# A change to a kernel

A Trainium2 kernel in raw Bass. Each change is traced through the code before it is run; then its result is given, and at the end why.

## The kernel

This version passes the check below. Parts that the changes do not touch are left out, as marked.

~~~python
from contextlib import ExitStack
import concourse.bass as bass
from concourse import mybir
F32 = mybir.dt.float32
I32 = mybir.dt.int32
BF16 = mybir.dt.bfloat16
U8 = mybir.dt.uint8
ALU = mybir.AluOpType
ACT = mybir.ActivationFunctionType
AX = mybir.AxisListType.X
P = 128
N, E, D = 6250, 106250, 128
HID = 64
HEADS, HEAD = 4, 32
BT = 4
BE = BT * P
SLOTS = 4
DEEP = 8
KEPT = 3
SET_UP = 32
TILES = -(-E // (P * BT * SLOTS)) * BT * SLOTS
BATCHES = TILES // BT
EP = TILES * P
GT = SLOTS * BT
GE = GT * P
GROUPS = TILES // GT
NT = -(-N // P)
NP = NT * P
NB = -(-NT // BT)
NSLOTS = 3
COMBS = 7
FAR = -3.0e38
EPS = 1e-5
W3 = D + HEADS
# ... lines 35 to 40 stand in the diff
    if isinstance(n, int) and n < depth:
        return
    eng.wait_ge(sem, n - depth + 1)
def landed(eng, sems, k, r, dmas=1):
    eng.wait_ge(sems[k], 16 * dmas * (r + 1))
# ... lines 46 to 49 left out
def pipeline(eng, count, slots, stages, first=0):
    lag_max = max(lag for lag, _ in stages)
    head = -(-(lag_max + slots) // slots)
    base, rounds = first // slots, count // slots
# ... lines 54 to 69 left out
class Phase:
    def __init__(self, nc, name):
        self.nc, self.name, self.sems, self.ctx = nc, name, [], ExitStack()
    def __enter__(self):
        return self
    def sb(self, name, shape, dtype=F32):
        return self.ctx.enter_context(self.nc.sbuf_tensor(f"{self.name}_{name}", shape, dtype))
    def ps(self, name, shape=(P, BE), dtype=F32):
        return self.ctx.enter_context(self.nc.psum_tensor(f"{self.name}_{name}", list(shape), dtype))
    def sem(self, name):
        s = self.nc.alloc_semaphore(name=f"{self.name}_{name}")
        self.sems.append(s)
        return s
    def slot_sems(self, name, count):
        return [self.sem(f"{name}{k}") for k in range(count)]
    def block(self):
        return self.ctx.enter_context(self.nc.Block(no_gpsimd_drain=True))
# ... lines 87 to 90 left out
class Chain:
    def __init__(self, eng, sem, per=0):
        self.eng, self.sem, self.per, self.j, self.n = eng, sem, per, 0, 0
    def item(self, n):
        assert self.j in (0, self.per), (self.j, self.per)
        self.n, self.j = n, 0
    def __call__(self, ins):
        self.j += 1
        ins.then_inc(self.sem, 1)
        self.eng.wait_ge(self.sem, self.n * self.per + self.j)
def rows(tile):
    return tile.rearrange("p a b -> p (a b)")
def cols(t):
    return slice(t * P, (t + 1) * P)
def build(nc, d, out):
    with ExitStack() as ctx:
        def sb(name, shape, dtype=F32):
            return ctx.enter_context(nc.sbuf_tensor(name, shape, dtype))
        def dram(name, shape, dtype=F32):
            return nc.dram_tensor(name, shape, dtype, kind="Internal").ap()
        g = {}
        g["ident"] = sb("ident", [P, P])
# ... lines 113 to 116 left out
        g["first"] = sb("first", [P, NT], I32)
        g["has"] = sb("has", [P, NT])
        g["mean"] = sb("mean", [P, NT])
# ... lines 120 to 135 left out
        g["tab"] = dram("tab", [NP, D])
        g["tab_h"] = dram("tab_h", [NP, W2])
# ... lines 138 to 143 stand in the diff
        g["dst2"] = dram("dst2", [2, EP], BF16)
        g["open"] = dram("open", [2, TILES], BF16)
        g["head_of"] = sb("head_of", [P, -(-TILES // P)], I32)
        g["last3"] = sb("last3", [P, NT], I32)
        g["dinv"] = sb("dinv", [P, NT])
# ... lines 149 to 156 stand in the diff
            for name, shape, dtype in (("ew", [P, TILES], F32), ("kept_low", [P, KEPT * (BATCHES // SLOTS), BE], U8), ("lane", [P, 1], F32),
                                       ("row", [P, HIGH], BF16), ("high", [P, TILES], F32)):
# ... lines 159 to 165 left out
class Setup:
    def __init__(self, ph, d, g):
        self.d, self.g = d, g
        self.dst = [ph.sb(f"dst{j}", [P, TILES], I32) for j in range(3)]
# ... lines 170 to 172 left out
        self.heads, self.tails = ph.sb("heads", [1, TILES], I32), ph.sb("tails", [1, TILES + 1], I32)
# ... lines 174 to 181 left out
        self.loads = [
            (w["W0x"][:, :], d["L0_gnn_weight"][0:D, :]), (w["W0a"][:, :], d["L0_gnn_weight"][D:2 * D, :]),
            (max_in[:, 0:D], d["L1_gnn_W1"][0:D, :]), (max_in[:, D:2 * D], d["L1_gnn_W1"][D:2 * D, :]),
            (wide["W1w"][:, :], d["L1_gnn_W1"][2 * D:2 * D + 1, :].to_broadcast([P, D])),
            (w["W2"][:, :], d["L1_gnn_W2"]),
            (w["U1x"][:, :], d["L1_gnn_U1"][0:D, :]), (w["U1a"][:, :], d["L1_gnn_U1"][D:2 * D, :]),
# ... lines 188 to 205 left out
    def sync_first(self, sp):
        d, chunk = self.d, lambda a: a.rearrange("(p i) -> p i", p=P)
        sp.dma_start(self.g["src"][:, :], d["src"]).then_inc(self.s_src, 16)
        for j in range(3):
            sp.dma_start(self.dst[j][:, :], chunk(d["dst"][j:j + EP])).then_inc(self.s_dst, 16)
        sp.dma_start(self.src[:, :], chunk(d["src_row"])).then_inc(self.s_dst, 16)
        sp.dma_start(self.heads[:, :], d["dst_lane"][0:1, :]).then_inc(self.s_rim, 16)
        sp.dma_start(self.tails[:, 1:TILES + 1], d["dst_lane"][P - 1:P, :]).then_inc(self.s_rim, 16)
        sp.dma_start(self.tails[:, 0:1], d["dst"][0:1].rearrange("(a n) -> a n", a=1)).then_inc(self.s_rim, 16)
# ... lines 215 to 239 left out
        for to, a in self.loads:
# ... lines 241 to 245 left out
    def tensor_first(self, pe, pX):
        g = self.g
        pe.wait_ge(self.s_id, 2)
        pe.wait_ge(self.s_x, 16)
        for n in range(NB):
            room(pe, self.s_tc, n, 2)
            for t in tiles_of(n):
                m = pe.transpose(pX[n % 2][:, cols(t - n * BT)], g["x"][:, t, :], g["ident"][:, :])
            m.then_inc(self.s_tp, 1)
        pe.wait_ge(self.s_tc, NB)
    def pool_first(self, gp):
        ident = self.g["ident"]
        gp.memset(ident[:, :], 0.0).then_inc(self.s_id, 1)
        gp.wait_ge(self.s_id, 1)
        gp.affine_select(out=ident[:, :], in_=ident[:, :], compare_op=ALU.not_equal, fill=1.0, base=0,
                         pattern=[[-1, P]], channel_multiplier=1).then_inc(self.s_id, 1)
    def vector_first(self, v):
        g, dst, far, half_i, halves, opens = self.g, self.dst, self.far, self.half_i, self.halves, self.opens
        link = Chain(v, self.s_link)
# ... lines 265 to 273 left out
        v.tensor_copy(self.low[:, :], self.src[:, :]).then_inc(self.s_mask, 1)
        link(v.tensor_scalar(half_i[0][:, :], dst[1][:, :], LO, None, ALU.arith_shift_right))
        v.tensor_copy(halves[0][:, :], half_i[0][:, :]).then_inc(self.s_mask, 1)
        link(v.tensor_scalar(half_i[1][:, :], dst[1][:, :], P - 1, None, ALU.bitwise_and))
        v.tensor_copy(halves[1][:, :], half_i[1][:, :]).then_inc(self.s_mask, 1)
        v.wait_ge(self.s_rim, 48)
        v.tensor_tensor(opens[:, 0, :], self.heads[:, :], self.tails[:, 0:TILES], ALU.not_equal)
# ... lines 281 to 286 stand in the diff
    HOTS = 4
    def __init__(self, ph, d, g):
        self.d, self.g = d, g
        self.dst, self.work = (ph.sb(n, [P, TILES], I32) for n in ("dst", "dwork"))
        self.low, self.high = g["dlow"], g["dhigh"]
        self.row_i, self.row = ph.sb("row_i", [P, P], I32), ph.ps("row", (P, BE))
        self.hot_low = [ph.sb(f"hotl{k}", [P, self.HT, P], BF16) for k in range(self.HOTS)]
        self.hot_high = [ph.sb(f"hoth{k}", [P, self.HT, HIGH], BF16) for k in range(self.HOTS)]
# ... lines 295 to 316 stand in the diff
    def sync_stage(self, sp):
        seed = self.g["seed"].rearrange("(p t) f -> p t f", p=P)
        def fill(n, k, r):
            if k % SLOTS == 0:
# ... lines 321 to 333 stand in the diff
        v.tensor_scalar(self.dst[:, :], self.dst[:, :], P - 1, None, ALU.bitwise_and).then_inc(self.s_made, 1)
        v.wait_ge(self.s_made, 5)
        v.tensor_copy(self.high[:, :], self.work[:, :]).then_inc(self.s_made, 1)
        v.tensor_copy(self.low[:, :], self.dst[:, :]).then_inc(self.s_made, 1)
        v.wait_ge(self.s_made, 7)
    def vector_stage(self, v):
        def hot(n, k, r):
            room(v, self.s_hist, n, self.HOTS)
            h, m = k % self.HOTS, self.HT
            v.tensor_tensor(self.hot_low[h][:, :, :], self.row[:, 0:P].unsqueeze(1).to_broadcast([P, m, P]),
                            self.low[:, bass.ds(n * m, m)].unsqueeze(2).to_broadcast([P, m, P]), ALU.is_equal)
            v.tensor_tensor(self.hot_high[h][:, :, :], self.row[:, 0:HIGH].unsqueeze(1).to_broadcast([P, m, HIGH]),
                            self.high[:, bass.ds(n * m, m)].unsqueeze(2).to_broadcast([P, m, HIGH]), ALU.is_equal).then_inc(self.s_hot, 1)
        return hot
# ... lines 348 to 350 left out
    def tensor_stage(self, pe):
        def count(n, k, r):
            need(pe, self.s_hot, n)
            h = k % self.HOTS
            for t in range(self.HT):
                m = pe.matmul(self.p_count[:, 0:HIGH], self.hot_low[h][:, t, :], self.hot_high[h][:, t, :],
                              start=False, stop=False, skip_group_check=True)
            m.then_inc(self.s_hist, 1)
        return count
    def tensor_after(self, pe):
        pe.matmul(self.p_count[:, 0:HIGH], self.nought[:, :], self.nought[:, 0:HIGH], start=False, stop=True, skip_group_check=True).then_inc(self.s_tail, 1)
        pe.wait_ge(self.s_count, 1)
# ... lines 363 to 371 stand in the diff
        v.wait_ge(self.s_tail, 1)
        v.tensor_copy(self.count[:, :], self.p_count[:, 0:HIGH]).then_inc(self.s_count, 1)
        v.wait_ge(self.s_tail, 2)
        v.tensor_tensor_scan(self.upto[:, :], self.unit[0:HIGH, :], self.p_turn[0:HIGH, 0:P], 0.0, ALU.mult, ALU.add).then_inc(self.s_cum, 1)
        v.wait_ge(self.s_tail, 3)
        link(v.tensor_copy(self.before[:, :], self.p_turn[0:HIGH, P:P + 1]))
        v.tensor_scalar(self.upto[:, :], self.upto[:, :], self.before[:, 0:1], None, ALU.add).then_inc(self.s_off, 1)
# ... lines 379 to 384 left out
        v.wait_ge(self.s_tail, 4)
        link(v.tensor_copy(a[:, :], self.p_turn[:, 2 * P:2 * P + HIGH]))
# ... lines 387 to 392 stand in the diff
        link(v.tensor_scalar(a[:, :], a[:, :], -1.0, 0.0, ALU.add, ALU.max))
        link(v.tensor_copy(self.last_i[:, :], a[:, :]))
# ... lines 395 to 406 left out
        link(v.tensor_tensor(a[:, :], a[:, :], g["has"][:, :], ALU.mult))
        link(v.tensor_scalar(a[:, :], a[:, :], float(EP), None, ALU.add))
        link(v.tensor_copy(g["first"][:, :], a[:, :]))
def edge_buffers(ph, width, depth=DEEP):
    gath = [ph.sb(f"gath{k}", [P, BT, width]) for k in range(depth)]
    return gath, ph.slot_sems("gath", depth), ph.sem("go")
def gatherer(gp, g, table, gath, s_gath, s_go, s_free, pace, s_copied=None):
    depth = len(gath)
    for n in range(BATCHES):
# ... lines 416 to 420 left out
        for t in range(BT):
# ... lines 422 to 425 left out
            gp.indirect_dma_start(out=gath[k][:, t, :], out_offset=None, in_=table,
                                  in_offset=bass.IndirectOffsetOnAxis(ap=g["src"][:, tile:tile + 1], axis=0)).then_inc(s_gath[k], 16)
def short(k, r):
    return k % SLOTS, r * (DEEP // SLOTS) + k // SLOTS
def on_short(f):
    return lambda n, k, r: f(n, *short(k, r))
def start_of(acc, n, k):
    return 0.0 if isinstance(n, int) and n == 0 else acc[(k - 1) % len(acc)][:, BE - 1:BE]
# ... lines 434 to 461 stand in the diff
        def _(gp):
            setup.pool_first(gp)
            beside.pool_before(gp)
            gp.wait_ge(setup.s_src, 16)
# ... lines 466 to 481 stand in the diff
                    room(pe, s_added, n, 1)
# ... lines 483 to 495 stand in the diff
                    need(v, s_own, n)
# ... lines 497 to 508 stand in the diff
        room(pe, s_back, n, 2)
        for t in range(BT):
# ... lines 511 to 525 stand in the diff
        eng.dma_start(run[:, bass.ds(n * BT, BT), :], back[k][:, :, :]).then_inc(s_out[k], 16)
    return store
def copy_rows(act, back, pB, s_ret, s_back, s_out):
    def copy(n, k, r):
        need(act, s_ret, n)
        stored(act, s_out, k, r)
        act.activation(rows(back[k][:, :, :]), pB[k % 2][:, :], ACT.Copy).then_inc(s_back, 1)
    return copy
def all_stored(eng, s_out):
    for k in range(len(s_out)):
        eng.wait_ge(s_out[k], 16 * BATCHES // len(s_out))
def edges_conv(nc, g, ew):
    with Phase(nc, "L2") as ph:
        slot = lambda name, shape, dtype=F32: [ph.sb(f"{name}{k}", shape, dtype) for k in range(SLOTS)]
        mask, low = [ph.sb(f"mask{k}", [P, SLOTS * BE], U8) for k in range(DEEP // SLOTS)], [ph.sb(f"low{k}", [P, BE], BF16) for k in range(2)]
        sent, scaled, back = (slot(n, [P, BT, D]) for n in ("sent", "scaled", "back"))
        acc, hot_low, off_high = slot("acc", [P, BE]), slot("hotl", [P, BE], BF16), slot("offh", [P, BT, HIGH])
        scale, total = slot("scale", [P, BT]), slot("total", [P, BT])
        part = [ph.sb(f"part{k}", [P, BT, HIGH]) for k in range(2)]
        kept_low, lane, row, high = g["kept_low"], g["lane"], g["row"], g["high"]
        pT = [ph.ps(f"pT{k}") for k in range(2)]
        pB = [ph.ps(f"pB{k}") for k in range(2)]
        pL = [ph.ps(f"pL{k}") for k in range(2)]
        s_hotl, s_offh, s_look, s_part, s_scale, s_turn, s_scan, s_ret, s_back, s_sum, s_mgo, s_hotk, s_gated = (ph.sem(n) for n in
            ("hotl", "offh", "look", "part", "scale", "turn", "scan", "ret", "back", "sum", "mgo", "hotk", "gated"))
        s_sent, s_out = (ph.slot_sems(n, SLOTS) for n in ("sent", "out"))
        s_low = ph.slot_sems("low", DEEP // SLOTS)
        s_mask = ph.slot_sems("mask", DEEP // SLOTS)
        run = g["run"].rearrange("(p t) f -> p t f", p=P)
        table = g["sent"].rearrange("(p t) f -> p t f", p=P)
# ... lines 556 to 603 left out
            def turn(n, k, r):
                need(pe, s_scale, n)
                room(pe, s_scan, n, 2)
                for t in range(BT):
                    m = pe.transpose(pT[k % 2][:, cols(t)], scaled[k][:, t, :], g["ident"][:, :])
                m.then_inc(s_turn, 1)
# ... lines 610 to 626 left out
            def scan(n, k, r):
                need(v, s_turn, n)
                landed(v, s_mask, k // SLOTS, r)
                room(v, s_ret, n, SLOTS)
                room(v, s_scan, n, 1)
                v.tensor_tensor_scan(acc[k % SLOTS][:, :], mask[k // SLOTS][:, in_group(k)], pT[k % 2][:, :],
                                     start_of(acc, n, k), ALU.mult, ALU.add).then_inc(s_scan, 1)
# ... lines 634 to 644 left out
def in_group(k):
    return slice(k % SLOTS * BE, (k % SLOTS + 1) * BE)
def group_load(sp, table, mask, s_mask, s_free, s_mgo):
    lanes = mask[0].shape[0]
    def load(n, k, r):
        if k % SLOTS == 0:
            room(sp, s_free, n + SLOTS - 1, DEEP)
            sp.sem_inc(s_mgo, 1)
            sp.dma_start(mask[k // SLOTS][:, :], table[bass.ds(n * BE, GE)].unsqueeze(0).to_broadcast([lanes, GE])).then_inc(s_mask[k // SLOTS], 16)
    return load
# ... lines 655 to 657 left out
        gath, s_gath, s_go = edge_buffers(ph, D)
        slot = lambda name, width=BE, dtype=F32: [ph.sb(f"{name}{k}", [P, width], dtype) for k in range(SLOTS)]
# ... lines 660 to 662 left out
        seed, sent, dest, pre, hid, acc = (slot(n) for n in ("seed", "sent", "dest", "pre", "hid", "acc"))
        back = [ph.sb(f"back{k}", [P, BT, D]) for k in range(SLOTS)]
        pA = [ph.ps(f"pA{k}") for k in range(2)]
        pS = [ph.ps(f"pS{k}") for k in range(2)]
        pM = [ph.ps(f"pM{k}") for k in range(2)]
        pB = [ph.ps(f"pB{k}") for k in range(2)]
        s_wt, s_sent, s_turn, s_turns, s_dest, s_pre, s_hid, s_msg, s_max, s_ret, s_back = (ph.sem(n) for n in
            ("wt", "sent", "turn", "turns", "dest", "pre", "hid", "msg", "max", "ret", "back"))
        s_seed, s_out = (ph.slot_sems(n, SLOTS) for n in ("seed", "out"))
        s_same = ph.slot_sems("same", 2)
        s_own, s_kept, s_mgo, s_far, s_fresh = (ph.sem(n) for n in ("own", "kept", "mgo", "far", "fresh"))
        run = g["run"].rearrange("(p t) f -> p t f", p=P)
# ... lines 675 to 701 left out
            def turn(n, k, r):
                need(pe, s_sent, n)
                room(pe, s_pre, n, 2)
                for t in range(BT):
                    m = pe.transpose(pA[k % 2][:, cols(t)], sent[k][:, cols(t)], g["ident"][:, :])
                m.then_inc(s_turn, 1)
# ... lines 708 to 765 left out
def edges_gate(nc, g, ew):
    w = g["w"]
    H = slice(0, HID)
    ONE = 3 * HIGH
    with Phase(nc, "L2a") as ph:
        gath, s_gath, s_go = edge_buffers(ph, W2)
        slot = lambda name, width=BE, dtype=F32, p=HID: [ph.sb(f"{name}{k}", [p, width], dtype) for k in range(SLOTS)]
# ... lines 773 to 779 left out
        nought = ph.sb("nought", [P, ONE], BF16)
        row_i, lane_i, work = ph.sb("row_i", [P, P], I32), ph.sb("lane_i", [P, 1], I32), ph.sb("work", [P, TILES], I32)
        deg, left = ph.sb("deg", [P, NT]), ph.sb("left", [P, HIGH])
        pA = [ph.ps(f"pA{k}") for k in range(2)]
# ... lines 784 to 786 left out
        row, mark_high = pG[:, 0:P], pG[:, P:P + BT * HIGH].rearrange("p (t h) -> p t h", t=BT)
        s_turn, s_turns, s_dest, s_pre, s_hid, s_dot, s_z, s_tgo, s_ew, s_iota, s_row, s_link, s_parts, s_hot, s_hist, s_deg, s_high, s_split = (
            ph.sem(n) for n in ("turn", "turns", "dest", "pre", "hid", "dot", "z", "tgo", "ew", "iota", "row", "link", "parts", "hot", "hist", "deg",
                                "high", "split"))
        s_same, s_seed = ph.slot_sems("same", 2), ph.slot_sems("seed", SLOTS)
        s_aside, s_kept, s_prep, s_mgo = ph.slot_sems("aside", DEEP), ph.sem("kept"), ph.sem("prep"), ph.sem("mgo")
# ... lines 793 to 834 left out
            def count(n, k, r):
                need(pe, s_hot, n)
                for t in range(BT):
                    m = pe.matmul(pH[:, 0:ONE], hot_low[k % SLOTS][:, t, :], hot_part[k % SLOTS][:, t, :, :].rearrange("p j h -> p (j h)"),
                                  start=False, stop=False, skip_group_check=True)
                m.then_inc(s_hist, 1)
# ... lines 841 to 850 left out
            v.tensor_copy(g["row"][:, :], row_i[:, 0:HIGH])
# ... lines 852 to 925 left out
GROW = GT * HEADS
# ... lines 927 to 935 left out
        gath, s_gath, s_go = edge_buffers(ph, 2 * D, LONG)
        slot = lambda name, shape, dtype=F32, c=2: [ph.sb(f"{name}{k}", shape, dtype) for k in range(c)]
# ... lines 938 to 941 left out
        back = slot("back", [P, BT, W3], F32, SLOTS)
# ... lines 943 to 951 left out
        lane_i, lane = ph.sb("lane_i", [P, TILES], I32), ph.sb("lane", [P, TILES])
# ... lines 953 to 956 left out
        row = ph.sb("row", [GROW, 2])
        pD, pG, pP, pF = (ph.ps(n) for n in ("pD", "pG", "pP", "pF"))
        pQ, pR = [ph.ps(f"pQ{k}") for k in range(2)], [ph.ps(f"pR{k}") for k in range(2)]
# ... lines 960 to 963 left out
        s_pair, s_seed, s_out = (ph.slot_sems(n, SLOTS) for n in ("pair", "seed", "out"))
        s_mask, s_fout, s_rim = (ph.slot_sems(n, 2) for n in ("mask", "fout", "rim"))
        run = g["run3"][0:EP, :].rearrange("(p t) f -> p t f", p=P)
        seeds = g["seed"].rearrange("(p t) f -> p t f", p=P)
        tiled = lambda a: a.rearrange("p (t f) -> p t f", t=BT)
# ... lines 969 to 1206 left out
def steps(count, slots, stages):
    for s in range(count + max(lag for lag, _ in stages)):
        for lag, f in stages:
            n = s - lag
            if 0 <= n < count:
                f(n, n % slots, n // slots)
# ... lines 1213 to 1216 left out
def nodes(nc, g, layer, out):
    w, wide = g["w"], g["wide"]
    last_layer = layer == 3
    width = W3 if last_layer else D
    table = g["run3"] if last_layer else g["run"]
    index = g["last3"] if last_layer else g["last"]
    with Phase(nc, f"N{layer}") as ph:
        if last_layer:
            nodes_out(nc, ph, g, out, table, index)
        else:
            nodes_on(nc, ph, g, layer, table, index)
def fetch_rows(gp, index, table, got, s_got, s_go):
    for n in range(NB):
        for tile in tiles_of(n):
            gp.indirect_dma_start(out=got[:, tile, :], out_offset=None, in_=table,
                                  in_offset=bass.IndirectOffsetOnAxis(ap=index[:, tile:tile + 1], axis=0)).then_inc(s_got[n], 16)
# ... lines 1233 to 1251 left out
def nodes_on(nc, ph, g, layer, table, index):
# ... lines 1253 to 1256 left out
    seed_at = {0: D, 1: W2, 2: 2 * D}[layer]
    to, tw = {0: (g["tab"], D), 1: (g["tab_h"], W2), 2: (g["tab_kv"], 2 * D)}[layer]
# ... lines 1259 to 1271 stand in the diff
        part, base = (slot(n, [P, BT, D]) for n in ("part", "base"))
        square, weight = ph.sb("square", [P, NT]), ph.sb("weight", [P, NT])
        w_skip, junk = ph.sb("w_skip", [P, D]), ph.sb("junk", [P, BT, D])
    pA, pU, pX = (ph.ps(n) for n in ("pA", "pU", "pX"))
    pY = ph.ps("pY")
    pT = [ph.ps(f"pT{j}") for j in range(ring)]
    (s_go, s_gz, s_agg, s_turn, s_aT, s_u, s_uT, s_y, s_sum, s_var, s_std, s_inv, s_xn, s_turnx, s_xnT, s_tab, s_comb, s_link, s_eps, s_part,
     s_pad, s_cgo, s_pre, s_plus, s_root, s_kept) = (ph.sem(n) for n in ("go", "gz", "agg", "turn", "aT", "u", "uT", "y", "sum", "var", "std", "inv", "xn", "turnx", "xnT", "tab",
                                         "comb", "link", "eps", "part", "pad", "cgo", "pre", "plus", "root", "kept"))
    s_got = ph.slot_sems("got", NB)
    s_own = ph.slot_sems("own", NB if layer == 2 else 0)
# ... lines 1283 to 1288 left out
    span = lambda n: slice(n * BT, n * BT + len(tiles_of(n)))
    flat = lambda n: slice(n * BE, n * BE + len(tiles_of(n)) * P)
    count = lambda n: len(tiles_of(n))
    over = lambda a, m: a.unsqueeze(2).to_broadcast([P, m, D])
    tiled = lambda a, m: a.unsqueeze(1).to_broadcast([P, m, D])
    def scattered(n):
# ... lines 1295 to 1301 stand in the diff
            for tile in tiles_of(n):
                gp.indirect_dma_start(out=g["seed"], out_offset=bass.IndirectOffsetOnAxis(ap=g["first"][:, tile:tile + 1], axis=0),
# ... lines 1304 to 1311 left out
    def _(sp):
        def store(n, k, r):
            sp.wait_ge(s_comb, bank_at(n) + banks(n))
            sp.dma_start(by_tile(to)[:, span(n), :], comb[k][:, 0:count(n), 0:tw]).then_inc(s_tout[k], 16)
            if layer == 2:
                sp.dma_start(by_tile(g["tab_q"])[:, span(n), :], comb[k][:, 0:count(n), seed_at:seed_at + D]).then_inc(s_tout[k], 16)
        if layer == 2:
            for n in range(NB):
                sp.dma_start(own_rows[:, span(n), :], by_tile(g["tab_h"])[:, span(n), HID:W2]).then_inc(s_own[n], 16)
        steps(NB, COMBS, [(0, store)])
        for n in range(NB - COMBS, NB):
# ... lines 1323 to 1328 stand in the diff
            for t in range(count(n)):
                m = pe.transpose(pA[:, cols(t)], agg[k][:, t, :], g["ident"][:, :])
            m.then_inc(s_turn, 1)
        def hidden(n, k, r):
            need(pe, s_aT, n)
            room(pe, s_pre, n, 1)
            pe.matmul(pU[:, 0:count(n) * P], w["U1a"][:, :], aT[k][:, 0:count(n) * P], start=True, stop=True).then_inc(s_u, 1)
        def result(n, k, r):
# ... lines 1337 to 1344 stand in the diff
                    m = pe.matmul(pY[:, cols(t)], uT[k][:, cols(t)], w["U2"][:, :], start=True, stop=True)
            m.then_inc(s_y, 1)
        def turn_new(n, k, r):
# ... lines 1348 to 1352 left out
        def tables(n, k, r):
            need(pe, s_xnT, n)
            for j in range(banks(n)):
                if n >= 1:
                    pe.wait_ge(s_comb, bank_at(n - 1) + j + 1)
                for t in range(j * per, min((j + 1) * per, count(n))):
                    first = (t - j * per) * fw
                    m = pe.matmul(pT[j][:, first:first + fw], g["xT"][:, cols(n * BT + t)], follow[:, :], start=True, stop=True)
                m.then_inc(s_tab, 1)
        def root_rows(n, k, r):
            room(pe, s_kept, n, 2)
# ... lines 1364 to 1370 stand in the diff
    def _(v):
        link = Chain(v, s_link)
# ... lines 1373 to 1376 left out
        if layer == 2:
            link(v.tensor_tensor(weight[:, :], g["dinv"][:, :], g["has"][:, :], ALU.mult))
            link(v.tensor_tensor(w_skip[:, :], wide["beta"][:, D:2 * D], wide["beta"][:, 2 * D:3 * D], ALU.subtract))
# ... lines 1380 to 1391 stand in the diff
        def add_own(n, k, r):
            need(v, s_u, n)
            room(v, s_uT, n, NSLOTS)
            m = count(n) * P
            v.tensor_tensor(u[k][:, 0:m], pU[:, 0:m], g["xT"][:, flat(n)], ALU.add).then_inc(s_pre, 1)
        def gather_up(n, k, r):
            m = count(n)
            mine = y[k][:, 0:m, :]
            if layer < 2:
                if layer == 1:
# ... lines 1402 to 1408 stand in the diff
                link(v.tensor_tensor(base[k][:, 0:m, :], g["x"][:, span(n), :], part[k][:, 0:m, :], ALU.add))
                v.wait_ge(s_got[n], 16 * m)
                for t in range(m):
                    tile = n * BT + t
                    ins = v.scalar_tensor_tensor(y[k][:, t, :], got[:, tile, :], weight[:, tile:tile + 1], base[k][:, t, :], ALU.mult, ALU.add)
            ins.then_inc(s_sum, 1)
# ... lines 1415 to 1477 left out
OUT_RUNS = [0, 4, *range(12, NT - 12, 8), NT - 7, NT - 3, NT]
def nodes_out(nc, ph, g, out, table, index):
    wide = g["wide"]
    RUNS, MOST = len(OUT_RUNS) - 1, 8
# ... lines 1482 to 1518 left out
        def add(n, k, r):
            need(pe, s_part, n)
            room(pe, s_sum, n, 2)
            for j in range(0, count(n), BT):
                m = min(BT, count(n) - j)
                mine = pY[n % 2][j // BT][:, 0:m * P]
                pe.matmul(mine, g["ident"][:, :], rows(y[k][:, j:j + m, :]), start=True, stop=False)
                a = pe.matmul(mine, g["ident"][:, :], rows(g["x"][:, OUT_RUNS[n] + j:OUT_RUNS[n] + j + m, :]), start=False, stop=True)
            a.then_inc(s_both, 1)
# ... lines 1528 to 1612 left out
~~~

## The check

Each version is built for the chip and then run in the instruction-level simulator with its race detector on. The run must end, and the outputs must be finite and agree with the reference within bounds. A version can fail by a data race, a semaphore race, a deadlock, NaN or inf, wrong values, a read of memory that it has not written, or a refusal by the build. The simulator fills memory that was never written with NaN and refuses most reads of bytes that still belong to an earlier tile.

## Change 1, to the kernel above

~~~diff
--- before.py
+++ after.py
@@ -35,6 +35,9 @@
 W2 = HID + D
 LO = 7
 HIGH = NP // P
+RANK_ROWS = 104
+RANK_TILES = TILES // RANK_ROWS
+RANKS = NP + BE
 def need(eng, sem, n):
     eng.wait_ge(sem, n + 1)
 def room(eng, sem, n, depth):
@@ -138,6 +141,8 @@
         g["low"] = dram("low", [EP], BF16)
         g["low8"] = dram("low8", [EP], U8)
         g["same8"] = dram("same8", [EP], U8)
+        g["batch_base"], g["tile_off"] = dram("batch_base", [BATCHES], I32), dram("tile_off", [TILES], I32)
+        g["place_row"] = dram("place_row", [NP], U8)
         g["sent"] = dram("sent", [EP, D])
         g["tab_kv"] = dram("tab_kv", [NP, 2 * D])
         g["tab_q"] = dram("tab_q", [NP, D])
@@ -149,8 +154,11 @@
         g["dinv_low"] = sb("dinv_low", [P, 3, HIGH], BF16)
         with ExitStack() as early:
             g["xT"] = early.enter_context(nc.sbuf_tensor("xT_early", [P, NT * P], F32))
-            edges_sum(nc, d, g)
-            nodes(nc, g, 0, out)
+            with ExitStack() as first:
+                for name, shape, dtype in (("sums", [P, RANKS], F32), ("node_base", [1, NT], I32), ("place", [P, NP], U8), ("lane1", [P, 1], F32)):
+                    g[name] = first.enter_context(nc.sbuf_tensor("f_" + name, shape, dtype))
+                edges_sum(nc, d, g)
+                nodes(nc, g, 0, out)
             edges_max(nc, d, g)
             nodes(nc, g, 1, out)
         with ExitStack() as both:
@@ -281,6 +289,61 @@
         link(v.tensor_tensor(opens[:, 1, :], self.heads[:, :], self.tails[:, 1:TILES + 1], ALU.not_equal))
         link(v.tensor_scalar(opens[:, :, :], opens[:, :, :], FAR, None, ALU.mult))
         v.tensor_tensor(opens[:, 1, :], opens[:, 1, :], opens[:, 0, :], ALU.min).then_inc(self.s_open, 1)
+class Ranks:
+    def __init__(self, ph, d, g):
+        self.d, self.g = d, g
+        rows_of = lambda n: ph.sb(n, [RANK_ROWS, RANK_TILES * P], I32)
+        self.now, self.prev = rows_of("rnow"), rows_of("rprev")
+        long = RANK_TILES * P
+        self.mark, self.cum = g["sums"][0:RANK_ROWS, 0:long], g["sums"][0:RANK_ROWS, long:2 * long]
+        self.before, self.base = ph.sb("rbefore", [RANK_ROWS, 1]), ph.sb("rbase", [RANK_ROWS, 2, RANK_TILES])
+        self.base_i = ph.sb("rbase_i", [RANK_ROWS, 2, RANK_TILES], I32)
+        self.local = ph.sb("rlocal", [P, TILES])
+        self.batch_base, self.tile_off = ph.sb("rbatch_base", [1, BATCHES], I32), ph.sb("rtile_off", [1, TILES], I32)
+        self.s_rows, self.s_link, self.s_cum, self.s_local, self.s_before, self.s_turned, self.s_lane, self.s_base, self.s_kept, self.s_line = (
+            ph.sem(n) for n in ("rrows", "rlink", "rcum", "rlocal", "rbefore", "rturned", "rlane", "rbase", "rkept", "rline"))
+    def sync_first(self, sp):
+        rows_of = lambda a: a.rearrange("(p i) -> p i", p=RANK_ROWS)
+        sp.dma_start(self.now[:, :], rows_of(self.d["dst"][1:1 + EP])).then_inc(self.s_rows, 16)
+        sp.dma_start(self.prev[:, :], rows_of(self.d["dst"][0:EP])).then_inc(self.s_rows, 16)
+    def sync_lines(self, sp):
+        sp.wait_ge(self.s_base, 1)
+        sp.dma_start(self.g["batch_base"].rearrange("(p t) -> p t", p=RANK_ROWS), self.base_i[:, 0, 0:RANK_TILES // BT]).then_inc(self.s_kept, 16)
+        sp.dma_start(self.g["tile_off"].rearrange("(p t) -> p t", p=RANK_ROWS), self.base_i[:, 1, :]).then_inc(self.s_kept, 16)
+        sp.wait_ge(self.s_kept, 32)
+        sp.dma_start(self.batch_base[:, :], self.g["batch_base"].unsqueeze(0)).then_inc(self.s_line, 16)
+        sp.dma_start(self.tile_off[:, :], self.g["tile_off"].unsqueeze(0)).then_inc(self.s_line, 16)
+    def tensor_first(self, pe, tri, s_tri, s_id, pR, p_before):
+        pe.wait_ge(s_tri, 2)
+        pe.wait_ge(self.s_cum, 1)
+        pe.matmul(p_before[0:RANK_ROWS, 0:1], tri[0:RANK_ROWS, 0:RANK_ROWS], self.cum[:, RANK_TILES * P - 1:RANK_TILES * P], start=True, stop=True).then_inc(self.s_before, 1)
+        pe.wait_ge(s_id, 2)
+        pe.wait_ge(self.s_local, 1)
+        for j in range(RANK_TILES):
+            m = pe.transpose(pR[j // BT][:, j % BT * RANK_ROWS:(j % BT + 1) * RANK_ROWS], self.mark[:, cols(j)], self.g["ident"][0:RANK_ROWS, 0:RANK_ROWS])
+        m.then_inc(self.s_turned, 1)
+    def vector_first(self, v, pR, p_before):
+        link = Chain(v, self.s_link)
+        tiled = lambda a: a.rearrange("p (t e) -> p t e", t=RANK_TILES)
+        v.wait_ge(self.s_rows, 32)
+        link(v.tensor_tensor(self.mark, self.now[:, :], self.prev[:, :], ALU.not_equal))
+        v.tensor_tensor_scan(self.cum, self.mark, self.mark, 0.0, ALU.add, ALU.max).then_inc(self.s_cum, 1)
+        v.wait_ge(self.s_cum, 1)
+        heads = tiled(self.cum)[:, :, 0]
+        v.tensor_tensor(tiled(self.mark), tiled(self.cum), heads.unsqueeze(2).to_broadcast([RANK_ROWS, RANK_TILES, P]), ALU.subtract).then_inc(self.s_local, 1)
+        v.wait_ge(self.s_before, 1)
+        link(v.tensor_copy(self.before[:, :], p_before[0:RANK_ROWS, 0:1]))
+        link(v.tensor_scalar(self.base[:, 0, :], heads, self.before[:, 0:1], -1.0, ALU.add, ALU.add))
+        batched = lambda a: a.rearrange("p (b t) -> p b t", t=BT)
+        own = batched(self.base[:, 0, :])
+        link(v.tensor_tensor(batched(self.base[:, 1, :]), own, own[:, :, 0:1].to_broadcast([RANK_ROWS, RANK_TILES // BT, BT]), ALU.subtract))
+        link(v.tensor_copy(self.base_i[:, 0, 0:RANK_TILES // BT], own[:, :, 0]))
+        v.tensor_copy(self.base_i[:, 1, :], self.base[:, 1, :]).then_inc(self.s_base, 1)
+        v.wait_ge(self.s_turned, 1)
+        by_turn = self.local[:, :].rearrange("e (p j) -> e j p", j=RANK_TILES)
+        for h in range(RANK_TILES // BT):
+            v.tensor_copy(by_turn[:, h * BT:(h + 1) * BT, :], pR[h][:, 0:BT * RANK_ROWS].rearrange("e (j p) -> e j p", j=BT)).then_inc(self.s_lane, 1)
+        v.wait_ge(self.s_lane, RANK_TILES // BT)
 class NodeEdges:
     HT = 2 * BT
     STEPS = TILES // HT
@@ -295,22 +358,28 @@
         self.nought, self.unit = ph.sb("nought", [P, P], BF16), ph.sb("unit", [P, P], BF16)
         self.count = ph.sb("count", [P, HIGH])
         self.upto, self.before = ph.sb("upto", [HIGH, P]), ph.sb("before", [HIGH, 1])
-        self.tri = ph.sb("tri", [HIGH, HIGH])
+        self.tri = ph.sb("tri", [P, P])
+        self.all, self.near = ph.sb("all", [P, 1]), ph.sb("near", [P, NT])
+        self.lane_i = ph.sb("nlane_i", [P, 1], I32)
+        self.place8 = ph.sb("place8", [NT, P], U8)
+        self.sofar, self.base, self.unit_row = ph.sb("sofar", [1, NT]), ph.sb("nbase", [1, NT]), ph.sb("unit_row", [1, NT])
         self.a, self.b, self.c, self.e, self.f = (ph.sb(n, [P, NT]) for n in ("ta", "tb", "tc", "te", "tf"))
         self.first_i, self.part_i, self.last_i = (ph.sb(n, [P, NT], I32) for n in ("firsti", "parti", "lasti"))
         self.zero = ph.sb("zeros", [P, D])
         self.p_count, self.p_turn = ph.ps("pH", (P, BE)), ph.ps("pG", (P, BE))
         self.s_fill = ph.slot_sems("fill", 2)
         (self.s_dst, self.s_iota, self.s_tri, self.s_zero, self.s_made, self.s_hot, self.s_hist, self.s_off,
-         self.s_tail, self.s_link, self.s_count, self.s_cum) = (ph.sem(n) for n in ("ndst", "iota", "tri", "zero", "made", "hot",
-            "hist", "offd", "tail", "link", "count", "cum"))
+         self.s_tail, self.s_link, self.s_count, self.s_cum, self.s_has, self.s_near, self.s_place, self.s_row, self.s_spread) = (
+            ph.sem(n) for n in ("ndst", "iota", "tri", "zero", "made", "hot", "hist", "offd", "tail", "link", "count", "cum", "has", "near", "place",
+                                "prow", "pspread"))
     def pool_before(self, gp):
         gp.memset(self.zero[:, :], 0.0).then_inc(self.s_zero, 1)
         gp.iota(self.row_i[:, :], [[1, P]], base=0, channel_multiplier=0).then_inc(self.s_iota, 1)
+        gp.iota(self.lane_i[:, :], [[1, 1]], base=1, channel_multiplier=1).then_inc(self.s_iota, 1)
         gp.memset(self.tri[:, :], 1.0).then_inc(self.s_tri, 1)
         gp.wait_ge(self.s_tri, 1)
         gp.affine_select(out=self.tri[:, :], in_=self.tri[:, :], compare_op=ALU.is_gt, fill=0.0, base=0,
-                         pattern=[[1, HIGH]], channel_multiplier=-1).then_inc(self.s_tri, 1)
+                         pattern=[[1, P]], channel_multiplier=-1).then_inc(self.s_tri, 1)
     def sync_before(self, sp):
         sp.dma_start(self.dst[:, :], self.d["dst_lane"]).then_inc(self.s_dst, 16)
         sp.wait_ge(self.s_zero, 1)
@@ -321,13 +390,22 @@
                 stored(sp, self.s_fill, k // SLOTS, r)
                 sp.dma_start(seed[:, bass.ds(n * BT, GT), :], self.zero[:, :].unsqueeze(1).to_broadcast([P, GT, D])).then_inc(self.s_fill[k // SLOTS], 16)
         return fill
+    def sync_after(self, sp):
+        sp.wait_ge(self.s_place, 1)
+        sp.dma_start(self.g["place_row"].rearrange("(t p) -> t p", p=P), self.place8[:, :]).then_inc(self.s_row, 16)
+        sp.wait_ge(self.s_row, 16)
+        sp.dma_start(self.g["place"][:, :], self.g["place_row"].unsqueeze(0).to_broadcast([P, NP])).then_inc(self.s_spread, 16)
+        sp.wait_ge(self.s_spread, 16)
     def all_filled(self, sp):
         for k in range(2):
             sp.wait_ge(self.s_fill[k], 16 * GROUPS // 2)
     def vector_before(self, v):
         v.memset(self.unit[:, :], 1.0).then_inc(self.s_made, 1)
         v.memset(self.nought[:, :], 0.0).then_inc(self.s_made, 1)
-        v.wait_ge(self.s_iota, 1)
+        v.memset(self.all[:, :], 1.0)
+        v.memset(self.unit_row[:, :], 1.0)
+        v.wait_ge(self.s_iota, 2)
+        v.tensor_copy(self.g["lane1"][:, :], self.lane_i[:, :])
         v.tensor_copy(self.row[:, 0:P], self.row_i[:, :]).then_inc(self.s_made, 1)
         v.wait_ge(self.s_dst, 16)
         v.tensor_scalar(self.work[:, :], self.dst[:, :], LO, None, ALU.arith_shift_right).then_inc(self.s_made, 1)
@@ -363,9 +441,14 @@
         pe.transpose(self.p_turn[0:HIGH, 0:P], self.count[:, :], self.g["ident"][:, :]).then_inc(self.s_tail, 1)
         pe.wait_ge(self.s_cum, 1)
         pe.wait_ge(self.s_tri, 2)
-        pe.matmul(self.p_turn[0:HIGH, P:P + 1], self.tri[:, :], self.upto[:, P - 1:P], start=True, stop=True).then_inc(self.s_tail, 1)
+        pe.matmul(self.p_turn[0:HIGH, P:P + 1], self.tri[0:HIGH, 0:HIGH], self.upto[:, P - 1:P], start=True, stop=True).then_inc(self.s_tail, 1)
         pe.wait_ge(self.s_off, 1)
         pe.transpose(self.p_turn[:, 2 * P:2 * P + HIGH], self.upto[:, :], self.g["ident"][0:HIGH, 0:HIGH]).then_inc(self.s_tail, 1)
+        pe.wait_ge(self.s_has, 1)
+        pe.matmul(self.p_turn[:, 3 * P:3 * P + NT], self.tri[:, :], self.g["has"][:, :], start=True, stop=True)
+        pe.matmul(self.p_turn[0:1, 3 * P + HIGH:3 * P + 2 * HIGH], self.all[:, :], self.g["has"][:, :], start=True, stop=True).then_inc(self.s_tail, 1)
+        pe.wait_ge(self.s_near, 1)
+        pe.transpose(self.p_count[0:NT, 0:P], self.near[:, :], self.g["ident"][:, :]).then_inc(self.s_tail, 1)
     def vector_after(self, v):
         g, link = self.g, Chain(v, self.s_link)
         a, b, c, e, f = self.a, self.b, self.c, self.e, self.f
@@ -387,6 +470,16 @@
         link(v.tensor_tensor(b[:, :], a[:, :], self.count[:, :], ALU.subtract))
         link(v.tensor_copy(self.first_i[:, :], b[:, :]))
         link(v.tensor_scalar(g["has"][:, :], self.count[:, :], 0.0, None, ALU.is_gt))
+        v.sem_inc(self.s_has, 1)
+        v.wait_ge(self.s_tail, 5)
+        link(v.tensor_scalar(self.near[:, :], self.p_turn[:, 3 * P:3 * P + NT], 1.0, None, ALU.add))
+        v.tensor_tensor(self.near[:, :], self.near[:, :], g["has"][:, :], ALU.mult).then_inc(self.s_near, 1)
+        per_tile = self.p_turn[0:1, 3 * P + HIGH:3 * P + 2 * HIGH]
+        link(v.tensor_tensor_scan(self.sofar[:, :], self.unit_row[:, :], per_tile, 0.0, ALU.mult, ALU.add))
+        link(v.tensor_tensor(self.base[:, :], self.sofar[:, :], per_tile, ALU.subtract))
+        link(v.tensor_copy(g["node_base"][:, :], self.base[:, :]))
+        v.wait_ge(self.s_tail, 6)
+        v.tensor_copy(self.place8[:, :], self.p_count[0:NT, 0:P]).then_inc(self.s_place, 1)
         link(v.tensor_scalar(c[:, :], self.count[:, :], 1.0, None, ALU.max))
         link(v.reciprocal(b[:, :], c[:, :]))
         link(v.tensor_tensor(g["mean"][:, :], b[:, :], g["has"][:, :], ALU.mult))
@@ -434,28 +527,27 @@
 def edges_sum(nc, d, g):
     with Phase(nc, "L0") as ph:
         gath, s_gath, s_go = edge_buffers(ph, D)
-        mask = [ph.sb(f"mask{k}", [P, GE], U8) for k in range(2)]
-        acc = [ph.sb(f"acc{k}", [P, BE]) for k in range(SLOTS)]
-        back = [ph.sb(f"back{k}", [P, BT, D]) for k in range(SLOTS)]
-        pT = [ph.ps(f"pT{k}") for k in range(2)]
-        pB = [ph.ps(f"pB{k}") for k in range(2)]
-        s_turn, s_scan, s_ret, s_back = (ph.sem(n) for n in ("turn", "scan", "ret", "back"))
-        s_mask, s_out = ph.slot_sems("mask", 2), ph.slot_sems("out", SLOTS)
-        run = g["run"].rearrange("(p t) f -> p t f", p=P)
-        pX = [ph.ps("pX"), pT[1]]
-        setup, beside = Setup(ph, d, g), NodeEdges(ph, d, g)
+        pick = [ph.sb(f"pick{k}", [P, BT, P]) for k in range(SLOTS)]
+        pW = [ph.ps(f"pW{k}") for k in range(2)]
+        pR = [ph.ps(f"pR{k}") for k in range(2)]
+        s_turn, s_pick, s_add, s_zero = (ph.sem(n) for n in ("turn", "pick", "add", "cleared"))
+        pX = [ph.ps("pX"), pW[1]]
+        setup, beside, ranks = Setup(ph, d, g), NodeEdges(ph, d, g), Ranks(ph, d, g)
         half = beside.STEPS
-        s_own, s_added, s_mgo = ph.sem("own"), ph.sem("added"), ph.sem("mgo")
+        s_own, s_added = ph.sem("own"), ph.sem("added")
+        sums = g["sums"]
         turns = [half + j * 2 * DEEP for j in range(5)] + [BATCHES]
         stretches = [(turns[j], turns[j + 1], range(3 * j, min(3 * j + 3, NB))) for j in range(5)]
         block = ph.block()
         @block.sync
         def _(sp):
             setup.sync_first(sp)
+            ranks.sync_first(sp)
             beside.sync_before(sp)
+            ranks.sync_lines(sp)
             setup.sync_rows(sp)
-            load, fill = group_load(sp, g["same8"], mask, s_mask, s_scan, s_mgo), beside.sync_stage(sp)
-            pipeline(sp, BATCHES, DEEP, [(0, load), (0, fill)])
+            pipeline(sp, BATCHES, DEEP, [(0, beside.sync_stage(sp))])
+            beside.sync_after(sp)
             beside.all_filled(sp)
             setup.sync_last(sp)
         @block.gpsimd
@@ -466,16 +558,21 @@
             gatherer(gp, g, d["x"], gath, s_gath, s_go, s_turn, [(s_turn, 11, SET_UP)])
         @block.tensor
         def _(pe):
+            ranks.tensor_first(pe, beside.tri, beside.s_tri, setup.s_id, pR, pW[0])
             setup.tensor_first(pe, pX)
-            def turn(n, k, r):
+            def into_ranks(n, k, r):
+                need(pe, s_pick, n)
+                room(pe, s_add, n, 2)
+                pe.matmul(pW[k % 2][:, :], beside.nought[:, :], nought_row, start=True, stop=False, skip_group_check=True)
                 landed(pe, s_gath, k, r, BT)
-                room(pe, s_scan, n, 2)
                 for t in range(BT):
-                    m = pe.transpose(pT[k % 2][:, cols(t)], gath[k][:, t, :], g["ident"][:, :])
+                    at = pe.value_load(ranks.tile_off[0:1, bass.ds(n * BT + t, 1)], min_val=0, max_val=BE - P) if t else 0
+                    m = pe.matmul(pW[k % 2][:, bass.ds(at, P)], gath[k][:, t, :], pick[k % SLOTS][:, t, :], start=False, stop=t == BT - 1, skip_group_check=True)
                 m.then_inc(s_turn, 1)
-            ret = on_short(turn_back(pe, g, acc, pB, s_scan, s_back, s_ret))
+            nought_row = beside.nought[:, 0:1].to_broadcast([P, BE])
             beside.tensor_before(pe)
-            pipeline(pe, half, DEEP, [(0, turn), (1, beside.tensor_stage(pe)), (2, ret)])
+            pe.wait_ge(ranks.s_line, 32)
+            pipeline(pe, half, DEEP, [(0, into_ranks), (1, beside.tensor_stage(pe))])
             beside.tensor_after(pe)
             for first, end, parts in stretches:
                 for n in parts:
@@ -483,13 +580,27 @@
                     for t in tiles_of(n):
                         m = pe.matmul(pX[0][:, cols(t - n * BT)], g["xT"][:, cols(t)], g["w"]["W0x"][:, :], start=True, stop=True)
                     m.then_inc(s_own, 1)
-                pipeline(pe, end, DEEP, [(0, turn), (2, ret)], first=first)
+                pipeline(pe, end, DEEP, [(0, into_ranks)], first=first)
         @block.vector
         def _(v):
+            row = beside.row[:, 0:P]
+            def marks(n, k, r):
+                room(v, s_turn, n, SLOTS)
+                v.tensor_tensor(pick[k % SLOTS][:, :, :], row.unsqueeze(1).to_broadcast([P, BT, P]),
+                                ranks.local[:, bass.ds(n * BT, BT)].unsqueeze(2).to_broadcast([P, BT, P]), ALU.is_equal).then_inc(s_pick, 1)
+            def add(n, k, r):
+                at = v.value_load(ranks.batch_base[0:1, bass.ds(n, 1)], min_val=0, max_val=NP - 1)
+                need(v, s_turn, n)
+                room(v, s_add, n, 1)
+                here = sums[:, bass.ds(at, BE)]
+                v.tensor_tensor(here, here, pW[k % 2][:, :], ALU.add).then_inc(s_add, 1)
+            ranks.vector_first(v, pR, pW[0])
             setup.vector_first(v)
-            scan = running_sum(v, pT, mask, acc, s_turn, s_mask, s_ret, s_scan)
+            v.memset(sums[:, :], 0.0).then_inc(s_zero, 1)
             beside.vector_before(v)
-            pipeline(v, half, DEEP, [(0, beside.vector_stage(v)), (0, scan)])
+            v.wait_ge(s_zero, 1)
+            v.wait_ge(ranks.s_line, 32)
+            pipeline(v, half, DEEP, [(0, marks), (0, beside.vector_stage(v)), (1, add)])
             beside.vector_after(v)
             for first, end, parts in stretches:
                 for n in parts:
@@ -497,12 +608,10 @@
                     m = len(tiles_of(n))
                     mine = g["x"][:, n * BT:n * BT + m, :]
                     v.tensor_tensor(mine, pX[0][:, 0:m * P].rearrange("p (t f) -> p t f", t=m), mine, ALU.add).then_inc(s_added, 1)
-                pipeline(v, end, DEEP, [(0, scan)], first=first)
+                pipeline(v, end, DEEP, [(0, marks), (1, add)], first=first)
         @block.scalar
         def _(act):
             setup.scalar_first(act, pX)
-            pipeline(act, BATCHES, SLOTS, [(2, copy_rows(act, back, pB, s_ret, s_back, s_out)), (2, store_rows(act, run, back, s_back, s_out))])
-            all_stored(act, s_out)
 def turn_back(pe, g, acc, pB, s_acc, s_back, s_ret):
     def ret(n, k, r):
         need(pe, s_acc, n)
@@ -511,15 +620,6 @@
             m = pe.transpose(pB[k % 2][:, cols(t)], acc[k][:, cols(t)], g["ident"][:, :])
         m.then_inc(s_ret, 1)
     return ret
-def running_sum(v, pT, mask, acc, s_turn, s_mask, s_ret, s_scan):
-    def scan(n, k, r):
-        need(v, s_turn, n)
-        landed(v, s_mask, k // SLOTS, r)
-        room(v, s_ret, n, SLOTS)
-        room(v, s_scan, n, 1)
-        v.tensor_tensor_scan(acc[k % SLOTS][:, :], mask[k // SLOTS][:, in_group(k)], pT[k % 2][:, :], start_of(acc, n, k), ALU.mult,
-                             ALU.add).then_inc(s_scan, 1)
-    return scan
 def store_rows(eng, run, back, s_back, s_out):
     def store(n, k, r):
         need(eng, s_back, n)
@@ -1259,13 +1359,15 @@
     per = BE // fw
     ring = BT // per
     slot = lambda name, shape, dtype=F32: [ph.sb(f"{name}{k}", shape, dtype) for k in range(NSLOTS)]
-    got = ph.sb("got", [P, NT, D])
+    got = ph.sb("got", [P, NT, D]) if layer else None
     agg, y = slot("agg", [P, BT, D]), slot("y", [P, BT, D])
     comb = [ph.sb(f"comb{k}", [P, BT, cw]) for k in range(COMBS)]
     st, mv, std, inv, off = (slot(n, s) for n, s in (("st", [P, BT, 6]), ("mv", [P, BT, 2]), ("std", [P, BT]), ("inv", [P, BT]), ("off", [P, BT])))
     eps = ph.sb("eps", [P, 1])
     if layer < 2:
         aT = slot("aT", [P, BE])
+    if layer == 0:
+        win, s_win = slot("win", [P, BT, P]), ph.sem("win")
     if layer == 1:
         uT, u = slot("uT", [P, BE]), slot("u", [P, BE])
     if layer == 2:
@@ -1295,7 +1397,8 @@
         return 16 * sum(count(q) for q in range(n % COMBS, n + 1, COMBS))
     @block.gpsimd
     def _(gp):
-        fetch_rows(gp, index, table, got, s_got, s_go)
+        if layer:
+            fetch_rows(gp, index, table, got, s_got, s_go)
         def scatter(n, k, r):
             gp.wait_ge(s_comb, bank_at(n) + banks(n))
             gp.sem_inc(s_gz, 1)
@@ -1323,6 +1426,12 @@
             sp.wait_ge(s_tout[n % COMBS], 16 * outs * (n // COMBS + 1))
     @block.tensor
     def _(pe):
+        def rank_rows(n, k, r):
+            need(pe, s_win, n)
+            room(pe, s_aT, n, 1)
+            for t in range(count(n)):
+                m = pe.matmul(pA[:, cols(t)], win[k][:, t, :], w["W0a"][:, :], start=True, stop=True)
+            m.then_inc(s_turn, 1)
         def turn_agg(n, k, r):
             need(pe, s_agg, n)
             room(pe, s_aT, n, 1)
@@ -1337,8 +1446,9 @@
             room(pe, s_sum, n, 1)
             if layer == 0:
                 need(pe, s_aT, n)
+                need(pe, s_agg, n)
                 for t in range(count(n)):
-                    m = pe.matmul(pY[:, cols(t)], aT[k][:, cols(t)], w["W0a"][:, :], start=True, stop=True)
+                    m = pe.matmul(pY[:, cols(t)], agg[k][:, t, :], aT[k][:, cols(t)], start=True, stop=True)
             else:
                 need(pe, s_uT, n)
                 for t in range(count(n)):
@@ -1364,7 +1474,7 @@
             for t in range(count(n)):
                 m = pe.matmul((pA, pU)[n % 2][:, cols(t)], g["xT"][:, cols(n * BT + t)], w["Wskip"][:, :], start=True, stop=True)
             m.then_inc(s_root, 1)
-        steps(NB, NSLOTS, {0: [(0, turn_agg), (4, turn_new), (1, result), (5, tables)],
+        steps(NB, NSLOTS, {0: [(0, rank_rows), (4, turn_new), (1, result), (5, tables)],
                            1: [(5, tables), (0, turn_agg), (4, turn_new), (0, hidden), (1, result)],
                            2: [(3, turn_new), (4, tables), (7, root_rows)]}[layer])
     @block.vector
@@ -1380,12 +1490,18 @@
             v.tensor_tensor(square[:, :], g["dinv"][:, :], g["dinv"][:, :], ALU.mult).then_inc(s_eps, 1)
         def prep(n, k, r):
             m = count(n)
-            v.wait_ge(s_got[n], 16 * m)
-            room(v, s_turn, n, NSLOTS)
-            mine, sums = got[:, span(n), :], agg[k][:, 0:m, :]
             if layer == 0:
-                v.tensor_tensor(sums, mine, over(g["mean"][:, span(n)], m), ALU.mult).then_inc(s_agg, 1)
+                room(v, s_turn, n, NSLOTS)
+                for t in range(m):
+                    at = v.value_load(g["node_base"][0:1, n * BT + t:n * BT + t + 1], min_val=0, max_val=NP - 1)
+                    ins = v.tensor_copy(win[k][:, t, :], g["sums"][:, bass.ds(at, P)])
+                ins.then_inc(s_win, 1)
+                room(v, s_y, n, NSLOTS)
+                v.tensor_scalar(rows(agg[k][:, 0:m, :]), g["place"][:, flat(n)], g["lane1"][:, 0:1], None, ALU.is_equal).then_inc(s_agg, 1)
             else:
+                v.wait_ge(s_got[n], 16 * m)
+                room(v, s_turn, n, NSLOTS)
+                mine, sums = got[:, span(n), :], agg[k][:, 0:m, :]
                 link(v.tensor_tensor(sums, mine, tiled(wide["b2"][:, :], m), ALU.add))
                 v.tensor_tensor(sums, sums, over(g["has"][:, span(n)], m), ALU.mult).then_inc(s_agg, 1)
                 v.tensor_tensor(g["x"][:, span(n), :], g["x"][:, span(n), :], tiled(wide["c2"][:, :], m), ALU.add).then_inc(s_plus, 1)
@@ -1402,7 +1518,12 @@
                     need(v, s_plus, n)
                 need(v, s_y, n)
                 room(v, s_xn, n, NSLOTS)
-                ins = v.tensor_tensor(mine, pY[:, 0:m * P].rearrange("p (t f) -> p t f", t=m), g["x"][:, span(n), :], ALU.add)
+                if layer == 1:
+                    ins = v.tensor_tensor(mine, pY[:, 0:m * P].rearrange("p (t f) -> p t f", t=m), g["x"][:, span(n), :], ALU.add)
+                else:
+                    for t in range(m):
+                        tile = n * BT + t
+                        ins = v.scalar_tensor_tensor(y[k][:, t, :], pY[:, cols(t)], g["mean"][:, tile:tile + 1], g["x"][:, tile, :], ALU.mult, ALU.add)
             else:
                 room(v, s_xn, n, NSLOTS)
                 need(v, s_part, n)
~~~

### Trace

1. The hunks, in diff order.
   - Constants: `RANK_ROWS`, `RANK_TILES`, `RANKS`.
   - DRAM: `batch_base`, `tile_off`, `place_row`.
   - SBUF for L0 and N0: `sums`, `node_base`, `place`, `lane1`.
   - New class `Ranks`, with ten semaphores.
   - `NodeEdges`: `tri` widened; `all`, `near`, `place8`, `unit_row`; a second iota; `sync_after`; two matmuls and a transpose on PE; a vector block.
   - `edges_sum`: scan, turn-back and stores become `marks`, `into_ranks` and `add`; `pT`, `pB` become `pW`, `pR`.
   - `running_sum` removed.
   - `nodes_on`, layer 0: `got` and its fetch dropped; `win`, `rank_rows`, a new `result`, `prep` and `gather_up`.

2. Sizes. E/2048 rounds up to 52, so TILES=832, BATCHES=208, EP=106496, NT=HIGH=49, NP=6272, RANKS=6784. 832/104 gives RANK_TILES=8 and 1024 edges a row. `mark` and `cum` take sums columns 0:2048, inside 6784. Each `pR` holds 4*104=416 floats, inside 512. PSUM banks in L0: pW 2, pR 2, pX, row, pH, pG, eight in all. They fit.

3. Rank arithmetic. The scan computes (mark+state) max mark, a running count. `tri` keeps 1 where column exceeds row, so the matmul gives counts of earlier rows. `base[:,0]` is heads+before-1, the rank of a tile's first edge. `local` is cum minus the tile head, 0..127. Tile t of a batch starts 128t edges on, so `tile_off` is at most 384=`BE - P`. An add at base up to 6271 ends at 6783, inside 6784. Row p, tile j is tile 8p+j, and `by_turn` writes column p*8+j. The indices agree.

4. Is scratch in `sums` cleared too early? `v.memset(sums[:, :], 0.0)` follows `vector_first`, which waited `s_before` (PE read of cum), its links on heads, and `s_turned` (PE reads of mark). The adds wait `s_zero`. Closed.

5. Is `pW[0]` overwritten while `before` is read? That copy is linked, and `into_ranks(0)` needs `s_pick`, issued later by vector. `pW[1]` serves setup's transposes, and PE ends those at `pe.wait_ge(self.s_tc, NB)`. Closed.

6. Startup cycle? PE waits `s_tri` 2 and `s_cum` 1. Pool produces `s_tri` with no wait on PE or vector. Vector needs `s_rows` 32 from sync's first DMAs. Vector's `s_before` comes from PE; `s_base` releases `sync_lines` before `sync_rows`. No printed line closes a cycle. `base_i` part 0 is linked and part 1 carries `s_base`. The two line copies are read after `s_kept` 32, and both readers wait `s_line` 32.

7. Accumulation in `into_ranks`. A zero matmul with start=True spans 512 columns of `pW[k%2]`, so all bits are set and data is zero. The four following matmuls use start=False, three of them at dynamic columns, and add, overlaps included; the Trainium skill's PSUM page states both behaviours. `nought` and `row` are written in `vector_before` before any `marks`, ended by `s_made` 7. The comparison has one PSUM input, `row`.

8. Slots. n=0: rooms skip. PE waits s_pick 1 and the gather, then raises s_turn to 1; vector adds at step 1. n=5: PE waits s_add 4, so batch 3 has left bank 1. `marks(5)` waits s_turn 2, so batch 1 has left pick 1. `add(5)` waits s_add 5, ordering overlapping windows of `sums`. n=207: PE waits s_add 206. The vector step order marks, hot, add(s-1) needs PE only through batch s-1, which needs add s-3. Stretches of 16 and a last of 40 are multiples of 8; with lag 0 the static head is 8 trips, and every depth used is at most 8. No stall appears.

9. Removed waits. `run` is no longer written in L0, and layer 0 no longer fetches it. Scalar keeps only setup work. The `got` wait and fetch go together under `if layer`. The gatherer is still freed by `s_turn`, incremented by the last matmul that reads the gather slot. Nothing reads a stale buffer.

10. Extra rows in `NodeEdges`. pG columns 384:433 and 433:482 fit after 256:305. `s_has` is raised after a linked write, so vector is not reading pG then. Tail values: matmuls 5, near transpose 6, matching vector's waits. `all` and `unit_row` carry no increment, but later vector increments are waited on before their use, and the queue is strict FIFO. `near` is at most 128, fitting U8. `place_row` is stored, waited at 16, spread, waited at 16. `lane1` is p+1 from an iota of base 1, after `s_iota` 2.

11. Layer 0 algebra. `win` is [feature, rank]; its matmul with W0a is [rank, out]. `agg` is one-hot [rank, node], since place equals lane+1; its matmul with aT gives [node, out], zero for nodes without edges. Scaling by `mean` and adding x matches the old product by linearity. Window end is at most 6271+128, below 6784, all cleared memory.

12. Node slots. For n=3, `prep` waits s_turn 1 and s_y 1. PE result(0) at step 1 needs s_aT and s_agg(0), and no sum. For n=6 it needs result(3), which needs s_sum 3, from trips before. The last, n=12, has one tile. `gather_up` reads one PSUM tensor, pY, beside x in SBUF. The scalar copy pA to aT lies in omitted lines, but `rank_rows` keeps the same s_turn and s_aT protocol.

13. Space. `sums` adds 27136 bytes and `place` 6272; pick, rnow, rprev and local add 8192, 8192 and 3328, with about 5 KB of smaller tiles. Mask, acc and back free 20480. Net growth in L0 is near 38 KB; the unprinted Setup and weight tiles prevent a total. Register use of `value_load` (three a batch on PE, eight batches a body) also rests on the unseen allocator.

14. Weighing. The riskiest new access is the in-place `sums[:, bass.ds(at, BE)]` with overlapping windows; `room(v, s_add, n, 1)` after `need(v, s_turn, n)` closes it. No certain fault stands; space or registers at build remain the residual risk. The forecast is a pass.

Verdict before the run: it passes the check (chance of passing: 75 in 100).

### Result

The version failed with a data race.

~~~text
RaceCondition: Single-core race (core 0)
READ(w_W0x) without proper synchronization with prior op WRITE(w_W0x) that updates L0_w to 16, but this READ only waited on L0_w >= 0. The prior op is SDMA packets on HWDGE queue of Activation (qActDynamicHW) engines 0,1,2,3,4,5,6,7,8,9,10,11,12,13,14,15 (#1 on engine 0).
Prior Instruction I-11423 : ACT DMACopy out=[dt.float32@w_W0x_set:[[128, 128], [1, 128]]] in=[dt.float32@in_L0_gnn_weight_set:[[128, 128], [1, 128]]] queue=qActDynamicHW mode=Copy oob_is_err=True cce_op=AluOpType.bypass single_packet=False ant_dge_precooked=True  update:S[L0_w]+=16
Current Instruction I-4854 :  PE Matmult out=[dt.float32@L0_pX_set:[[512, 128], [1, 128]]] in=[dt.float32@w_W0x_set:[[128, 128], [1, 128]], dt.float32@xT_early_set:[[6272, 128], [1, 128]]] start_tensor_calc=True stop_tensor_calc=True tile_size=(128, 128) tile_position=(0, 0) 
~~~

## Trying a fix

The PE matmul of `pX[0]` reads `w_W0x` while the ACT-queue DMA that fills it, raising `L0_w` to 16, is ordered before it by nothing: the read is credited with `L0_w >= 0`. In the stretches PE waits only on `s_added`, `s_pick`, `s_add` and the gather. Formerly ACT ran `copy_rows` after `setup.scalar_first`, and PE's `ret` took room on `s_back`; a wait for the weights inside `scalar_first`, likely in its left-out lines, then reached PE through `s_back`. Deleting the scalar pipeline and `ret` cut that path; step 9 weighed only buffers. A repair must order PE after ACT's setup. One increment behind `scalar_first`, waited before the first stretch, restores this for every read of `W0x` there. The `xT` copies keep their own wait on `s_tc`.

~~~diff
--- before.py
+++ after.py
@@ -535,5 +535,5 @@
         setup, beside, ranks = Setup(ph, d, g), NodeEdges(ph, d, g), Ranks(ph, d, g)
         half = beside.STEPS
-        s_own, s_added = ph.sem("own"), ph.sem("added")
+        s_own, s_added, s_set_up = ph.sem("own"), ph.sem("added"), ph.sem("set_up")
         sums = g["sums"]
         turns = [half + j * 2 * DEEP for j in range(5)] + [BATCHES]
@@ -575,4 +575,5 @@
             pipeline(pe, half, DEEP, [(0, into_ranks), (1, beside.tensor_stage(pe))])
             beside.tensor_after(pe)
+            pe.wait_ge(s_set_up, 1)
             for first, end, parts in stretches:
                 for n in parts:
@@ -613,4 +614,5 @@
         def _(act):
             setup.scalar_first(act, pX)
+            act.sem_inc(s_set_up, 1)
 def turn_back(pe, g, acc, pB, s_acc, s_back, s_ret):
     def ret(n, k, r):
~~~

ACT raises `s_set_up` only after `scalar_first`, and PE waits for it before any `W0x` matmul, so a weight wait in that function again covers the read. No cycle is added: the old PE already depended on ACT's later copies. The patch costs one semaphore and no SBUF. The main risk is that the unseen weight wait stands elsewhere, for example on the sync path that `s_mask` used to carry; a further hidden race in the new rank code is the other. Chance of passing: 72 in 100.

The patched version failed with a data race.

~~~text
RaceCondition: Single-core race (core 0)
READ(w_W0x) without proper synchronization with prior op WRITE(w_W0x) that updates L0_w to 16, but this READ only waited on L0_w >= 0. The prior op is SDMA packets on HWDGE queue of Activation (qActDynamicHW) engines 0,1,2,3,4,5,6,7,8,9,10,11,12,13,14,15 (#1 on engine 0).
Prior Instruction I-11424 : ACT DMACopy out=[dt.float32@w_W0x_set:[[128, 128], [1, 128]]] in=[dt.float32@in_L0_gnn_weight_set:[[128, 128], [1, 128]]] queue=qActDynamicHW mode=Copy oob_is_err=True cce_op=AluOpType.bypass single_packet=False ant_dge_precooked=True  update:S[L0_w]+=16
Current Instruction I-4855 :  PE Matmult wait:S[L0_set_up]>=1 out=[dt.float32@L0_pX_set:[[512, 128], [1, 128]]] in=[dt.float32@w_W0x_set:[[128, 128], [1, 128]], dt.float32@xT_early_set:[[6272, 128], [1, 128]]] start_tensor_calc=True stop_tensor_calc=True tile_size=(128, 128) tile_position=(0, 0) 
~~~

### A second try, on top of the first

The run shows that the first cause was wrong in one point. The PE matmul now carries `L0_set_up >= 1`, raised behind `scalar_first`, yet is still credited with `L0_w >= 0`, so ACT has not waited for the weight DMA that raises `L0_w` to 16. The deleted order likely came through SP, whose mask loads after `setup.sync_rows` fed `s_mask` and the scan, or through the ACT stores. Change 1 deleted both paths and gave the `W0x` matmul no wait of its own. A repair must tie the read to its DMA's full completion. The name and total of the weight semaphore are unprinted, so L0 loads its own copy of rows 0 to 127 of `L0_gnn_weight`, with its own semaphore, waited at 16 by PE before the first stretch.

~~~diff
--- before.py
+++ after.py
@@ -535,5 +535,6 @@
         setup, beside, ranks = Setup(ph, d, g), NodeEdges(ph, d, g), Ranks(ph, d, g)
         half = beside.STEPS
-        s_own, s_added, s_set_up = ph.sem("own"), ph.sem("added"), ph.sem("set_up")
+        s_own, s_added, s_w0x = ph.sem("own"), ph.sem("added"), ph.sem("own_w0x")
+        w0x = ph.sb("own_w0x_rows", [P, D])
         sums = g["sums"]
         turns = [half + j * 2 * DEEP for j in range(5)] + [BATCHES]
@@ -543,4 +544,5 @@
         def _(sp):
             setup.sync_first(sp)
+            sp.dma_start(w0x[:, :], d["L0_gnn_weight"][0:D, :]).then_inc(s_w0x, 16)
             ranks.sync_first(sp)
             beside.sync_before(sp)
@@ -575,10 +577,10 @@
             pipeline(pe, half, DEEP, [(0, into_ranks), (1, beside.tensor_stage(pe))])
             beside.tensor_after(pe)
-            pe.wait_ge(s_set_up, 1)
+            pe.wait_ge(s_w0x, 16)
             for first, end, parts in stretches:
                 for n in parts:
                     room(pe, s_added, n, 1)
                     for t in tiles_of(n):
-                        m = pe.matmul(pX[0][:, cols(t - n * BT)], g["xT"][:, cols(t)], g["w"]["W0x"][:, :], start=True, stop=True)
+                        m = pe.matmul(pX[0][:, cols(t - n * BT)], g["xT"][:, cols(t)], w0x[:, :], start=True, stop=True)
                     m.then_inc(s_own, 1)
                 pipeline(pe, end, DEEP, [(0, into_ranks)], first=first)
@@ -614,5 +616,4 @@
         def _(act):
             setup.scalar_first(act, pX)
-            act.sem_inc(s_set_up, 1)
 def turn_back(pe, g, acc, pB, s_acc, s_back, s_ret):
     def ret(n, k, r):
~~~

Every `W0x` product in L0 now reads `w0x`, written by one DMA whose full count of 16 PE awaits, so this race closes whatever the left-out lines wait on. The DMA waits on nothing, so it adds no cycle. The cost is 512 bytes per partition. The remaining risk is larger: another reader, such as layer 0's use of `W0a`, may have leaned on the same deleted order, and the dynamic windows have not yet been shown sound. Chance of passing: 66 in 100.

The patched version passed the check.

The run confirms that the read is closed; the patched version was not run on a chip. It cures the fault: PE waits for the full 16 of the one DMA that fills `w0x`. It gives up 512 bytes a partition and loads the same rows twice, as the entry in `self.loads` stays. Both tries guessed at the older order, and the first guess failed. The second try calls the name of the weight semaphore unprinted, but the messages print it as `L0_w`; what is not printed is the attribute that holds it in the code and its total. `w["W0a"]` in layer 0's `rank_rows` also has no printed wait.

## Why change 1 failed

The rule is that a reader must be ordered after the completion of the DMA that writes its data; the full increment of that DMA shows it, and the Trainium skill's DMA page states that nothing less than the full count means that the data has landed. The own-term product never had a printed wait of its own for the weights. It leaned on an order that other work carried.

The run of the first patch shows that the end of `scalar_first` did not carry it. Two deleted paths remain, and the printed lines do not decide between them. One is SP, whose mask loads came after `setup.sync_rows` and reached PE through the scan. The other is ACT's stores, whose completions `copy_rows` awaited through `stored` before it released PE.

By that page the missing order is real on a chip too.

The trace in hindsight. The forecast was wrong at step 9. It says "Scalar keeps only setup work" and closes with "Nothing reads a stale buffer". The second does not follow from the first. The step followed the removed data and the `got` wait, but not the waits of PE that went with the scan, the mask loads and the turn-back.

No step visited the stretch matmul on `W0x`, although it is printed right beside the edited `pipeline(pe, end, DEEP, ...)` call. `self.loads` shows `W0x` arriving by DMA. Asking who orders that read would have exposed the gap. Step 14 then left only space or registers as the residual risk and forecast a pass, which was wrong for the same reason.

The first try asked that, but answered with a handoff from an engine whose own wait was not printed. That the ACT queue issued the load did not mean that ACT had waited for it. The patched version waits on the completion itself and needs no such guess.

Step 10 leans on later vector increments and strict FIFO for `all`, which PE reads, and `unit_row`, which vector itself reads. The Trainium skill's VectorE page warns that queue order alone does not make a same-engine read-after-write safe. No message names a fault there, and those lines also stand in the patched version, which passed.

To carry over. When a change deletes a pipeline, list each cross-engine wait that goes with it, and for every DMA-loaded operand that a remaining engine reads, find the wait that still covers the load, even where the reading line is unchanged. Where none is found, wait on the load's own completion; a wait on the engine that issued it serves only if that engine is itself ordered after that completion.
